# A change to a kernel

A Trainium2 kernel in Tile. Each change is traced through the code before it is run; then its result is given, and at the end why.

## The inputs

From the reference program:

~~~python
kernel_name = 'mk_cond_resid_d2_seqx_r2_b4e9fa'
~~~

The reference program's inputs, by name, type and shape:

~~~text
x: float32 [8, 512, 512]
cond_256: float32 [8, 128]
mask_SxS_bk1: bool [512, 512]
L0_cond_Wq: float32 [512, 512]
L0_cond_Wk: float32 [512, 512]
L0_cond_Wv: float32 [512, 512]
L0_cond_Wo: float32 [512, 512]
L0_cond_rms_scale: float32 [512]
L0_cond_Wc: float32 [1024, 128]
L0_cond_bc: float32 [1024]
L1_cond_q_right: float32 [4, 128]
L1_cond_spectral_gate: float32 [1, 1, 1, 128]
~~~

## The kernel

This version passes the check below. Lines that stand in the diff are not repeated here, as marked.

~~~python
from contextlib import ExitStack
import concourse.bass as bass
import concourse.tile as tile
from concourse import mybir
from concourse._compat import with_exitstack
F32 = mybir.dt.float32
FR = mybir.dt.float32r
I32 = mybir.dt.int32
U8 = mybir.dt.uint8
AF = mybir.ActivationFunctionType
ALU = mybir.AluOpType
AX = mybir.AxisListType
PSUM = bass.MemoryType.PSUM
DRAM = bass.MemoryType.DRAM
B, S, E, P = 8, 512, 512, 128
H, D = 16, 32
NC = E // P
KL = 128
K0 = S - KL
SCALE = D ** -0.5
# ... lines 21 to 30 stand in the diff
    rmsT = sb.tile([P, NC], F32, name="rmsT")
    nc.sync.dma_start(rmsT, rms)
    qrT = sb.tile([P, 4], F32, name="qrT")
    nc.sync.dma_start(qrT, qr)
    gateT = sb.tile([P, 1], F32, name="gateT")
    nc.sync.dma_start(gateT, gate)
    sl = sb.tile([P, B], F32, name="sl")
    nc.scalar.activation(sl, condT, AF.Exp, scale=-1.0)
    nc.vector.tensor_scalar_add(sl, sl, 1.0)
    nc.vector.reciprocal(sl, sl)
    nc.vector.tensor_mul(sl, sl, condT)
# ... lines 42 to 50 stand in the diff
    nn = sb.tile([P, 2], F32, name="nn")
    nc.vector.tensor_mul(sq, condT, condT)
    nc.vector.tensor_reduce(nn[:, 0:1], sq, AX.X, ALU.add)
    sq2 = sb.tile([P, 4], F32, name="sq2")
    nc.vector.tensor_mul(sq2, qrT, qrT)
    nc.vector.tensor_reduce(nn[:, 1:2], sq2, AX.X, ALU.add)
    nc.vector.tensor_scalar_add(nn, nn, 1.0e-8)
    rn = sb.tile([P, 2], F32, name="rn")
    tn = sb.tile([P, 2], F32, name="tn")
    nc.scalar.activation(rn, nn, AF.Ln)
    nc.scalar.activation(rn, rn, AF.Exp, scale=-0.5)
    for _ in range(2):
        nc.vector.tensor_mul(tn, rn, rn)
        nc.vector.tensor_mul(tn, tn, nn)
        nc.vector.tensor_scalar(tn, tn, -0.5, 1.5, ALU.mult, ALU.add)
        nc.vector.tensor_mul(rn, rn, tn)
    ql = sb.tile([P, 2, 4], F32, name="ql4")
    qq = sb.tile([P, 2, 4], F32, name="qr4")
    nc.vector.tensor_scalar(ql[:, 0, :], condT[:, 0:4], rn[:, 0:1], None, ALU.mult)
    nc.vector.tensor_scalar(ql[:, 1, :], ql[:, 0, :], -1.0, None, ALU.mult)
    nc.vector.tensor_scalar(qq[:, 0, :], qrT, rn[:, 1:2], None, ALU.mult)
    nc.vector.tensor_scalar(qq[:, 0, :], qq[:, 0, :], gateT, None, ALU.mult)
    nc.vector.tensor_scalar(qq[:, 1, :], qq[:, 0, :], -1.0, None, ALU.mult)
    left = [[(0, 0), (1, 1), (2, 1), (3, 1)], [(1, 0), (0, 0), (3, 1), (2, 0)],
            [(2, 0), (3, 0), (0, 0), (1, 1)], [(3, 0), (2, 1), (1, 0), (0, 0)]]
    right = [[(0, 0), (1, 0), (2, 0), (3, 0)], [(1, 1), (0, 0), (3, 1), (2, 0)],
             [(2, 1), (3, 0), (0, 0), (1, 1)], [(3, 1), (2, 1), (1, 0), (0, 0)]]
    lm = sb.tile([P, 4, 4], F32, name="lm")
    rm = sb.tile([P, 4, 4], F32, name="rm")
    for i in range(4):
        for j in range(4):
            c, s = left[i][j]
# ... lines 83 to 89 stand in the diff
        nc.vector.tensor_tensor(dst, lm[:, :, k:k + 1].to_broadcast([P, 4, 4]),
                                rm[:, k:k + 1, :].to_broadcast([P, 4, 4]), ALU.mult)
        if k:
# ... lines 93 to 99 stand in the diff
    nc.scalar.preload_act_table_set("natural_log_exp_and_others")
# ... lines 101 to 178 stand in the diff
        keep = ctx.enter_context(tc.tile_pool(name="keep", bufs=1))
# ... lines 180 to 206 stand in the diff
        for i in range(2):
# ... lines 208 to 410 stand in the diff
                for n, op in enumerate(ops):
# ... lines 412 to 441 stand in the diff
    ident, ones, eps, wb, mod, nm = shared
    with ExitStack() as ctx:
        sb = ctx.enter_context(tc.tile_pool(name="wsb", bufs=1))
        ps = ctx.enter_context(tc.tile_pool(name="wps", bufs=2, space=PSUM))
        w = {}
        for key, src in (("q", wq), ("k", wk), ("v", wv), ("o", wo)):
            w[key] = sb.tile([P, NC, E], F32, name=f"w_{key}")
            nc.sync.dma_start(w[key], src)
        mk = sb.tile([P, NC, S], U8, name="wmk")
        nc.sync.dma_start(mk, mask.rearrange("(c p) t -> p c t", p=P))
        mb = sb.tile([P, NC, S], F32, name="wmb")
        nc.vector.tensor_copy(mb, mk)
        nc.vector.tensor_scalar(mb, mb, NEG, None, ALU.mult)
        for b in range(B):
            x = sb.tile([P, NC, S], F32, name=f"wx{b}", tag="wx")
            nc.sync.dma_start(x, xT[b])
            qk = {}
            for key in ("q", "k"):
                t = qk[key] = sb.tile([P, NC, S], F32, name=f"w{key}T{b}", tag=f"w{key}T")
                for c in range(NC):
                    pp = ps.tile([P, S], F32, name=f"wp{key}{b}{c}", tag="pp")
                    for e in range(NC):
                        nc.tensor.matmul(pp, w[key][:, e, c * P:(c + 1) * P], x[:, e, :],
                                         start=(e == 0), stop=(e == NC - 1))
                    nc.scalar.copy(t[:, c, :], pp)
            v = sb.tile([P, NC, E], F32, name=f"wv{b}", tag="wvv")
            for c in range(NC):
                pp = ps.tile([P, E], F32, name=f"wpv{b}{c}", tag="pp")
                for e in range(NC):
                    nc.tensor.matmul(pp, x[:, e, c * P:(c + 1) * P], w["v"][:, e, :],
                                     start=(e == 0), stop=(e == NC - 1))
                nc.scalar.copy(v[:, c, :], pp)
            a = sb.tile([P, NC, S], F32, name=f"wa{b}", tag="wa")
            for h in range(H):
                c, r0 = h // 4, 32 * (h % 4)
                pt = sb.tile([P, NC, S], F32, name=f"wpt{b}{h}", tag="wpt", bufs=2)
                for sc in range(NC):
                    pss = ps.tile([P, S], F32, name=f"wps{b}{h}{sc}", tag="pm")
                    nc.tensor.matmul(pss, qk["q"][r0:r0 + 32, c, sc * P:(sc + 1) * P], qk["k"][r0:r0 + 32, c, :],
                                     start=True, stop=True, tile_position=(r0, 0))
                    s = sb.tile([P, S], F32, name=f"ws{b}{h}{sc}", tag="ws", bufs=2)
                    nc.vector.scalar_tensor_tensor(s, pss, SCALE, mb[:, sc, :], ALU.mult, ALU.add)
                    st = sb.tile([P, 3], F32, name=f"wst{b}{h}{sc}", tag="wst", bufs=2)
                    nc.vector.tensor_reduce(st[:, 0:1], s, AX.X, ALU.max)
                    nc.vector.tensor_scalar(st[:, 1:2], st[:, 0:1], 0.1 * NEG, -1.0, ALU.max, ALU.mult)
                    nc.scalar.activation(s, s, AF.Exp, bias=st[:, 1:2])
                    nc.vector.tensor_reduce(st[:, 2:3], s, AX.X, ALU.add)
                    nc.vector.reciprocal(st[:, 2:3], st[:, 2:3])
                    nc.vector.tensor_scalar(s, s, st[:, 2:3], -1.0, ALU.mult, ALU.mult)
                    ptr = ps.tile([P, NC, P], F32, name=f"wptr{b}{h}{sc}", tag="ps")
                    for kc in range(NC):
                        nc.tensor.transpose(ptr[:, kc, :], s[:, kc * P:(kc + 1) * P], ident)
                    nc.scalar.copy(pt[:, :, sc * P:(sc + 1) * P], ptr)
                pav = ps.tile([32, S], F32, name=f"wpav{b}{h}", tag="pav", bufs=1)
                for kc in range(NC):
                    nc.tensor.matmul(pav, v[:, kc, 32 * h:32 * h + 32], pt[:, kc, :],
                                     start=(kc == 0), stop=(kc == NC - 1))
                ah = sb.tile([32, S], F32, name=f"wah{b}{h}", tag="wah", bufs=2)
                nc.scalar.copy(ah, pav)
                nc.sync.dma_start(a[r0:r0 + 32, c, :], ah)
            ss = sb.tile([P, S], F32, name=f"wss{b}", tag="wss")
            os = []
            for oc in range(NC):
                pp = ps.tile([P, S], F32, name=f"wpo{b}{oc}", tag="pp")
                for e in range(NC):
                    nc.tensor.matmul(pp, w["o"][:, e, oc * P:(oc + 1) * P], a[:, e, :],
                                     start=(e == 0), stop=(e == NC - 1))
                o = sb.tile([P, S], F32, name=f"wo{b}{oc}", tag="wo", bufs=4)
                nc.scalar.copy(o, pp)
                os.append(o)
                if oc == 0:
                    nc.scalar.activation(ss, o, AF.Square)
                else:
# ... lines 515 to 525 stand in the diff
    import concourse.bacc as bacc
    from concourse.bass_utils import run_bass_kernel_spmd
    def lay(w):
        return np.asarray(w).T.reshape(NC, P, E).transpose(1, 0, 2)
    x = np.asarray(x)
    cst = np.zeros((P, 2 * P + 1), np.float32)
    cst[:, 0:P] = np.eye(P)
    cst[:, P:2 * P] = np.arange(1, P + 1)
    cst[:, 2 * P] = np.arange(1, P + 1)
    hot = np.zeros((8, 8, KL), np.float32)
    hot[np.arange(8), np.arange(8)] = -1.0
    host = {
        "xT": x.transpose(0, 2, 1).reshape(B, NC, P, S).transpose(0, 2, 1, 3),
        "xk": x[:, K0:, :],
        "cond": np.asarray(cond_256).T,
        "mask": np.asarray(mask_SxS_bk1),
        "wq": lay(L0_cond_Wq),
        "wk": lay(L0_cond_Wk),
        "wv": lay(L0_cond_Wv),
        "wo": lay(L0_cond_Wo),
        "rms": np.asarray(L0_cond_rms_scale).reshape(NC, P).T,
        "wc": np.asarray(L0_cond_Wc).T,
        "bc": np.asarray(L0_cond_bc).reshape(8, P).T,
        "qr": np.asarray(L1_cond_q_right).T,
        "gate": np.asarray(L1_cond_spectral_gate).reshape(1, P).T,
        "cst": cst,
        "hot": hot.reshape(8, 8 * KL),
    }
    nc = bacc.Bacc("TRN2", target_bir_lowering=False, num_devices=1)
    arrays, args = {}, []
    for name, a in host.items():
        a = np.ascontiguousarray(a)
# ... lines 558 to 564 stand in the diff
    return y.transpose(0, 3, 2, 1).reshape(B, S, E)
~~~

## The check

Each version is built for the chip and then run in the instruction-level simulator with its race detector on. The run must end, and the outputs must be finite and agree with the reference within bounds. A version can fail by a data race, a semaphore race, a deadlock, NaN or inf, wrong values, a read of memory that it has not written, or a refusal by the build. The simulator fills memory that was never written with NaN and refuses most reads of bytes that still belong to an earlier tile. Tile gives a tile its slot at its first write; tiles of one tag take their slots in the order in which the code first writes them, while other ready work may be reordered; a deadlock over slots is found when the kernel is built.

## Change 1, to the kernel above

~~~diff
--- before.py
+++ after.py
@@ -21,10 +21,11 @@
 NEG = -1.0e30
 def f32(ap):
     return ap.bitcast(F32)
-def small_constants(nc, cs, sb, ps, cond, rms, wc, bc, qr, gate):
+def small_constants(nc, new, sb, ps, params, wb, mod, nm):
+    cond, rms, wc, bc, qr, gate = params
     condT = sb.tile([P, B], F32, name="condT")
     nc.sync.dma_start(condT, cond)
-    wcT = sb.tile([P, 2 * E], F32, name="wcT")
+    wcT = new("qh", "wcT", F32, (P, 2 * E))
     nc.sync.dma_start(wcT, wc)
     bcT = sb.tile([P, 8], F32, name="bcT")
     nc.sync.dma_start(bcT, bc)
@@ -42,9 +43,7 @@
     pm = ps.tile([P, 8, B], F32, name="pm", tag="pp")
     for j in range(8):
         nc.tensor.matmul(pm[:, j, :], wcT[:, j * P:(j + 1) * P], sl, start=True, stop=True)
-    mod = cs.tile([P, 8, B], F32, name="mod")
     nc.vector.tensor_tensor(mod, pm, bcT.unsqueeze(2).to_broadcast([P, 8, B]), ALU.add)
-    wb = cs.tile([P, NC, B], F32, name="wb")
     nc.vector.tensor_scalar(wb, mod[:, 4:8, :], -1.0, -1.0, ALU.mult, ALU.add)
     nc.vector.tensor_tensor(wb, wb, rmsT.unsqueeze(2).to_broadcast([P, NC, B]), ALU.mult)
     sq = sb.tile([P, B], F32, name="sqq")
@@ -83,7 +82,6 @@
             nc.vector.tensor_copy(lm[:, i, j:j + 1], ql[:, s, c:c + 1])
             c, s = right[i][j]
             nc.vector.tensor_copy(rm[:, i, j:j + 1], qq[:, s, c:c + 1])
-    nm = cs.tile([P, 4, 4], F32, name="nm")
     tm = sb.tile([P, 4, 4], F32, name="tm")
     for k in range(4):
         dst = nm if k == 0 else tm
@@ -93,7 +91,6 @@
             nc.vector.tensor_add(nm, nm, tm)
     for i in range(4):
         nc.vector.tensor_scalar_add(nm[:, i, i:i + 1], nm[:, i, i:i + 1], 1.0)
-    return wb, mod, nm
 @with_exitstack
 def tile_kernel(ctx, tc, xT, xk, cond, mask, wq, wk, wv, wo, rms, wc, bc, qr, gate, cst, hot, yT):
     nc = tc.nc
@@ -101,78 +98,82 @@
     cs = ctx.enter_context(tc.tile_pool(name="cs", bufs=1))
     fi = cs.tile([1, 1], I32, name="fi")
     ident = cs.tile([P, P], F32, name="ident")
-    iota = cs.tile([P, P + 1], F32, name="iota")
-    nc.sync.dma_start(ident, cst[:, 0:P])
-    nc.sync.dma_start(iota, cst[:, P:2 * P + 1])
     ones = cs.tile([P, P], F32, name="ones")
     nc.vector.memset(ones, 1.0)
     eps = cs.tile([P, 1], F32, name="eps")
     nc.vector.memset(eps, 1.0e-6)
-    sel = cs.tile([P, P], F32, name="sel")
-    deadb = cs.tile([P, KL], F32, name="deadb")
-    with tc.tile_pool(name="pre", bufs=1) as sb, tc.tile_pool(name="pre_ps", bufs=1, space=PSUM) as ps:
-        wb, mod, nm = small_constants(nc, cs, sb, ps, cond, rms, wc, bc, qr, gate)
-        mk = sb.tile([P, NC, S], U8, name="mk")
+    wb = cs.tile([P, NC, B], F32, name="wb")
+    mod = cs.tile([P, 8, B], F32, name="mod")
+    nm = cs.tile([P, 4, 4], F32, name="nm")
+    shared = (ident, ones, eps, wb, mod, nm)
+    params = (cond, rms, wc, bc, qr, gate)
+    narrow_path(tc, xT, xk, mask, wq, wk, wv, wo, cst, hot, params, yT, shared, fi)
+    wide = nc.values_load(fi[0:1, 0:1], min_val=0, max_val=1 << 26)
+    with tc.If(wide > 0):
+        wide_path(tc, xT, mask, wq, wk, wv, wo, yT, shared)
+def read_mask(nc, new, sb, ps, mask, cst, ident, ones, fi, sel, deadb):
+    iota = new("v", "iota", F32, (P, P + 1))
+    m0 = new("mt", "m0", U8)
+    mc = sb.tile([P, 1], U8, name="mc")
+    nc.sync.dma_start(m0, mask[0:1, :].to_broadcast([P, S]))
+    nc.sync.dma_start(mc, mask[0:1, K0:S].rearrange("o t -> t o"))
+    nc.sync.dma_start(iota, cst[:, P:2 * P + 1])
+    nc.sync.dma_start(ident, cst[:, 0:P])
+    m0f = new("nw2", "m0f")
+    nc.vector.tensor_copy(m0f[:, K0:S], m0[:, K0:S])
+    nc.vector.tensor_copy(deadb, m0f[:, K0:S])
+    livec = sb.tile([P, 1], F32, name="livec")
+    nc.vector.tensor_copy(livec, mc)
+    fl = sb.tile([P, 4], F32, name="fl")
+    nc.vector.tensor_reduce(fl[:, 2:3], deadb, AX.X, ALU.min)
+    nc.vector.tensor_scalar(deadb, deadb, fl[:, 2:3], None, ALU.subtract)
+    nc.vector.tensor_scalar(livec, livec, fl[:, 2:3], -1.0, ALU.subtract, ALU.mult)
+    nc.vector.tensor_scalar(livec, livec, 1.0, None, ALU.add)
+    lv = new("nw", "lv", F32, (P, KL))
+    nc.vector.tensor_scalar(lv, deadb, -1.0, 1.0, ALU.mult, ALU.add)
+    nc.vector.tensor_mul(lv, lv, iota[:, 0:P])
+    nc.vector.tensor_reduce(fl[:, 3:4], lv, AX.X, ALU.max)
+    oh = sb.tile([P, 1], F32, name="oh")
+    nc.vector.tensor_mul(oh, livec, iota[:, P:P + 1])
+    nc.vector.tensor_tensor(oh, oh, fl[:, 3:4], ALU.is_equal)
+    nc.vector.tensor_scalar(sel, ident, livec, None, ALU.mult)
+    nc.vector.scalar_tensor_tensor(sel, deadb, oh, sel, ALU.mult, ALU.add)
+    def flag():
+        mk = new("nw2", "mk", U8, (P, NC, S))
         nc.sync.dma_start(mk, mask.rearrange("(c p) t -> p c t", p=P))
-        m0 = sb.tile([P, S], U8, name="m0")
-        nc.sync.dma_start(m0, mask[0:1, :].to_broadcast([P, S]))
-        mc = sb.tile([P, 1], U8, name="mc")
-        nc.sync.dma_start(mc, mask[0:1, K0:S].rearrange("o t -> t o"))
-        df = sb.tile([P, NC, S], F32, name="df")
-        nc.vector.tensor_tensor(df, mk, m0.unsqueeze(1).to_broadcast([P, NC, S]), ALU.not_equal)
-        fl = sb.tile([P, 2], F32, name="fl")
-        nc.vector.tensor_reduce(fl[:, 0:1], df.rearrange("p c t -> p (c t)"), AX.X, ALU.add)
-        m0f = sb.tile([P, S], F32, name="m0f")
-        nc.vector.tensor_copy(m0f, m0)
+        nc.vector.tensor_copy(m0f[:, 0:K0], m0[:, 0:K0])
         nc.vector.tensor_reduce(fl[:, 1:2], m0f[:, 0:K0], AX.X, ALU.add)
-        nc.vector.scalar_tensor_tensor(fl[:, 0:1], fl[:, 0:1], float(K0), fl[:, 1:2], ALU.add, ALU.subtract)
-        pf = ps.tile([1, 1], F32, name="pf")
-        nc.tensor.matmul(pf, fl[:, 0:1], ones[:, 0:1], start=True, stop=True)
+        nc.vector.tensor_scalar(fl[:, 2:3], fl[:, 2:3], float(K0), None, ALU.add)
+        nc.vector.tensor_tensor(fl[:, 2:3], fl[:, 2:3], fl[:, 1:2], ALU.subtract)
+        for c in range(NC):
+            df = new("nw", f"df{c}")
+            nc.vector.tensor_tensor(df, mk[:, c, :], m0, ALU.not_equal)
+            nc.vector.tensor_reduce(fl[:, 0:1], df, AX.X, ALU.add)
+            nc.vector.tensor_add(fl[:, 2:3], fl[:, 2:3], fl[:, 0:1])
+        pf = ps.tile([1, 1], F32, name="pf", tag="pp")
+        nc.tensor.matmul(pf, fl[:, 2:3], ones[:, 0:1], start=True, stop=True)
         nc.vector.tensor_copy(fi, pf)
-        nc.vector.tensor_copy(deadb, m0f[:, K0:S])
-        livec = sb.tile([P, 1], F32, name="livec")
-        nc.vector.tensor_copy(livec, mc)
-        nc.vector.tensor_scalar(livec, livec, -1.0, 1.0, ALU.mult, ALU.add)
-        lv = sb.tile([P, KL], F32, name="lv")
-        nc.vector.tensor_scalar(lv, deadb, -1.0, 1.0, ALU.mult, ALU.add)
-        nc.vector.tensor_mul(lv, lv, iota[:, 0:P])
-        top = sb.tile([P, 1], F32, name="top")
-        nc.vector.tensor_reduce(top, lv, AX.X, ALU.max)
-        oh = sb.tile([P, 1], F32, name="oh")
-        nc.vector.tensor_mul(oh, livec, iota[:, P:P + 1])
-        nc.vector.tensor_tensor(oh, oh, top, ALU.is_equal)
-        nc.vector.tensor_scalar(sel, ident, livec, None, ALU.mult)
-        nc.vector.scalar_tensor_tensor(sel, deadb, oh, sel, ALU.mult, ALU.add)
-    wide = nc.values_load(fi[0:1, 0:1], min_val=0, max_val=1 << 26)
-    shared = (ident, ones, eps, wb, mod, nm)
-    with tc.If(wide < 1) as branch:
-        narrow_path(tc, xT, xk, wq, wk, wv, wo, hot, yT, shared, sel, deadb)
-    with branch.Else():
-        wide_path(tc, xT, mask, wq, wk, wv, wo, yT, shared)
-def finish_rstd(nc, pool, ps, ssq, ones, eps):
+    return flag
+def finish_rstd(nc, ps, ssq, v, r, ones, eps, eng):
     pss = ps.tile([P, S], F32, name="pss", tag="pp")
     nc.tensor.matmul(pss, ones, ssq, start=True, stop=True)
-    v = pool.tile([P, S], F32, name="v_ms", tag="nw", bufs=2)
     nc.scalar.activation(v, pss, AF.Identity, bias=eps, scale=1.0 / E)
-    r = pool.tile([P, S], F32, name="rstd", tag="rstd")
     nc.scalar.activation(r, v, AF.Ln)
     nc.scalar.activation(r, r, AF.Exp, scale=-0.5)
-    nc.gpsimd.tensor_tensor(v, v, r, ALU.mult)
-    nc.gpsimd.tensor_tensor(v, v, r, ALU.mult)
-    nc.gpsimd.tensor_scalar(v, v, -0.5, 1.5, ALU.mult, ALU.add)
-    nc.gpsimd.tensor_tensor(r, r, v, ALU.mult)
-    return r
+    eng.tensor_tensor(v, v, r, ALU.mult)
+    eng.tensor_tensor(v, v, r, ALU.mult)
+    eng.tensor_scalar(v, v, -0.5, 1.5, ALU.mult, ALU.add)
+    eng.tensor_tensor(r, r, v, ALU.mult)
 def finish_x1(nc, o, r, x, b, c, wb, mod):
     nc.vector.tensor_tensor(o, o, r, ALU.mult)
     nc.scalar.activation(o, o, AF.Identity, bias=mod[:, c, b:b + 1], scale=wb[:, c, b:b + 1])
     nc.gpsimd.tensor_tensor(o, o, x, ALU.add)
-def finish_y(nc, pool, x1, b, i, nm, yT):
-    y = pool.tile([P, S], F32, name=f"y{b}_{i}", tag="y", bufs=2)
-    nc.vector.tensor_scalar(y, x1[0], nm[:, i, 0:1], None, ALU.mult)
+def finish_y(nc, y, x1, b, i, nm, yT):
+    nc.scalar.activation(y, x1[0], AF.Copy, scale=nm[:, i, 0:1])
     for j in range(1, NC):
         nc.vector.scalar_tensor_tensor(y, x1[j], nm[:, i, j:j + 1], y, ALU.mult, ALU.add)
     nc.sync.dma_start(yT[b, :, i, :], y)
-def narrow_path(tc, xT, xk, wq, wk, wv, wo, hot, yT, shared, sel, deadb):
+def narrow_path(tc, xT, xk, mask, wq, wk, wv, wo, cst, hot, params, yT, shared, fi):
     nc = tc.nc
     ident, ones, eps, wb, mod, nm = shared
     with ExitStack() as ctx:
@@ -180,27 +181,82 @@
         sb = ctx.enter_context(tc.tile_pool(name="sb", bufs=1))
         dr = ctx.enter_context(tc.tile_pool(name="dr", bufs=1, space=DRAM))
         ps = ctx.enter_context(tc.tile_pool(name="ps", bufs=2, space=PSUM))
+        BUFS = {"raw": 3, "a": 14, "wq": 16, "qh": 2, "ql": 1, "xh": 6, "xl": 6, "o": 8, "p": 6, "y": 2,
+                "nw": 2, "nw2": 2, "v": 2, "xres": 2, "mt": 1, "mx": 2, "ss": 1, "rstd": 1}
+        def new(tag, name, dt=F32, shape=(P, S)):
+            return sb.tile(list(shape), dt, name=name, tag=tag, bufs=BUFS[tag])
+        qst = [keep.tile([P, 4, 2, S], FR, name=f"qst{i}") for i in range(2)]
+        kst = [keep.tile([P, 4, 2, KL], FR, name=f"kst{i}") for i in range(2)]
+        kbd = [keep.tile([P, 2, 4, KL], FR, name=f"kbd{i}") for i in range(2)]
+        sel = keep.tile([P, P], F32, name="sel")
+        deadb = keep.tile([P, KL], F32, name="deadb")
         kd = [dr.tile([B, NC, P, KL], F32, name=f"kd{i}") for i in range(2)]
         vd = dr.tile([B, P, E], F32, name="vd")
         split = {}
-        def load_split(key, w, tag, eng):
-            hi, lo = [], []
+        flag = read_mask(nc, new, keep, ps, mask, cst, ident, ones, fi, sel, deadb)
+        def load_split(key, w, tag, engs):
+            split[key] = ([], [])
             for c in range(NC):
-                raw = sb.tile([P, E], F32, name=f"raw_{key}{c}", tag="raw", bufs=2)
+                raw = new("raw", f"raw_{key}{c}")
                 nc.sync.dma_start(raw, w[:, c, :])
-                h = sb.tile([P, E], FR, name=f"{key}h{c}", tag=tag, bufs=16)
-                l = sb.tile([P, E], FR, name=f"{key}l{c}", tag=tag, bufs=16)
+                h = new(tag, f"{key}h{c}", FR)
+                l = new(tag, f"{key}l{c}", FR)
                 nc.scalar.copy(h, raw)
-                eng.tensor_tensor(l, raw, f32(h), ALU.subtract)
-                hi.append(h)
-                lo.append(l)
-            split[key] = (hi, lo)
-        qst = [keep.tile([P, 4, 2, S], FR, name=f"qst{i}") for i in range(2)]
-        kst = [keep.tile([P, 4, 2, KL], FR, name=f"kst{i}") for i in range(2)]
-        kbd = [keep.tile([P, 2, 4, KL], FR, name=f"kbd{i}") for i in range(2)]
-        hotf = sb.tile([8, 8 * KL], F32, name="hotf", tag="qh", bufs=2)
-        hotr = sb.tile([8, 8 * KL], FR, name="hotr", tag="qh", bufs=2)
-        biasr = sb.tile([1, KL], FR, name="biasr", tag="nw", bufs=2)
+                engs[c % len(engs)].tensor_tensor(l, raw, f32(h), ALU.subtract)
+                split[key][0].append(h)
+                split[key][1].append(l)
+        GB = 4
+        xr = {}
+        xks = {}
+        def load_xk(g):
+            for i in range(GB):
+                xr[g, i] = new("o", f"xr{g}{i}")
+                nc.sync.dma_start(xr[g, i], xk[g * GB + i])
+        def gather(g):
+            for e in range(NC):
+                h = new("xh", f"xkh{g}{e}", FR, (P, GB, KL))
+                l = new("xl", f"xkl{g}{e}", FR, (P, GB, KL))
+                pg = ps.tile([P, GB, KL], F32, name=f"pg{g}{e}", tag="pp")
+                for i in range(GB):
+                    nc.tensor.matmul(pg[:, i, :], xr[g, i][:, e * P:(e + 1) * P], sel, start=True, stop=True)
+                nc.scalar.copy(h, pg)
+                nc.vector.tensor_tensor(l, pg, f32(h), ALU.subtract)
+                xks[g, e] = (h, l)
+        def passes(key, x, e):
+            (h, l), (xh, xl) = (split[key][0][e], split[key][1][e]), x
+            return (h, xh), (l, xh), (h, xl)
+        def keys_of(g):
+            for c in range(NC):
+                pk = ps.tile([P, GB, KL], F32, name=f"pk{g}{c}", tag="pm" if c % 2 else "ps")
+                for e in range(NC):
+                    for n, (w, x) in enumerate(passes("k", xks[g, e], e)):
+                        nc.tensor.matmul(pk, w[:, c * P:(c + 1) * P], x,
+                                         start=(e == 0 and n == 0), stop=(e == NC - 1 and n == 2))
+                kh = new("p", f"kh{g}{c}", FR, (P, GB, KL))
+                kl = new("p", f"kl{g}{c}", FR, (P, GB, KL))
+                nc.scalar.copy(kh, pk)
+                nc.vector.tensor_tensor(kl, pk, f32(kh), ALU.subtract)
+                for n, t in enumerate((kh, kl)):
+                    nc.sync.dma_start(kd[n][g * GB:(g + 1) * GB, c].rearrange("b p t -> p b t"), f32(t))
+        def values_of(g):
+            for i in range(GB):
+                pv = ps.tile([P, E], F32, name=f"pv{g}{i}", tag="pp")
+                for e in range(NC):
+                    for n, (w, x) in enumerate(passes("v", xks[g, e], e)):
+                        nc.tensor.matmul(pv, x[:, i, :], w,
+                                         start=(e == 0 and n == 0), stop=(e == NC - 1 and n == 2))
+                vs = new("y", f"vs{g}{i}")
+                nc.scalar.copy(vs, pv)
+                nc.sync.dma_start(vd[g * GB + i], vs)
+        load_xk(0)
+        load_split("k", wk, "a", [nc.gpsimd, nc.vector])
+        gather(0)
+        load_split("v", wv, "a", [nc.gpsimd, nc.vector])
+        load_xk(1)
+        keys_of(0)
+        hotf = new("qh", "hotf", F32, (8, 8 * KL))
+        hotr = new("qh", "hotr", FR, (8, 8 * KL))
+        biasr = new("rstd", "biasr", FR, (1, KL))
         nc.sync.dma_start(hotf, hot)
         nc.scalar.copy(hotr, hotf)
         nc.scalar.activation(biasr, deadb[0:1, :], AF.Copy, scale=NEG)
@@ -208,203 +264,146 @@
             nc.vector.memset(f32(qst[i][96:128]), 1.0)
             nc.gpsimd.memset(f32(kbd[i]), 0.0)
             nc.sync.dma_start(f32(kst[i][96:104]).rearrange("p h c k -> p (h c k)"), f32(hotr))
-            for j in range(8):
-                nc.sync.dma_start(f32(kst[i][104:105, j // 2, j % 2, :]), f32(biasr))
-        load_split("k", wk, "a", nc.gpsimd)
-        load_split("v", wv, "a", nc.vector)
-        GB = 4
-        for g in range(B // GB):
-            xh = [sb.tile([P, GB, KL], FR, name=f"xkh{g}{e}", tag="xh", bufs=4) for e in range(NC)]
-            xl = [sb.tile([P, GB, KL], FR, name=f"xkl{g}{e}", tag="xl", bufs=4) for e in range(NC)]
-            xr = []
-            for i in range(GB):
-                t = sb.tile([P, E], F32, name=f"xr{g}{i}", tag="o", bufs=8)
-                nc.sync.dma_start(t, xk[g * GB + i])
-                xr.append(t)
-            for e in range(NC):
-                pg = ps.tile([P, GB, KL], F32, name=f"pg{g}{e}", tag="pp")
-                for i in range(GB):
-                    nc.tensor.matmul(pg[:, i, :], xr[i][:, e * P:(e + 1) * P], sel, start=True, stop=True)
-                nc.scalar.copy(xh[e], pg)
-                nc.vector.tensor_tensor(xl[e], pg, f32(xh[e]), ALU.subtract)
-            def passes(wkey, e):
-                h, l = split[wkey]
-                return ((h[e], xh[e]), (l[e], xh[e]), (h[e], xl[e]))
-            for c in range(NC):
-                pk = ps.tile([P, GB, KL], F32, name=f"pk{g}{c}", tag="pp")
-                for e in range(NC):
-                    for n, (w, x) in enumerate(passes("k", e)):
-                        nc.tensor.matmul(pk, w[:, c * P:(c + 1) * P], x,
-                                         start=(e == 0 and n == 0), stop=(e == NC - 1 and n == 2))
-                kh = sb.tile([P, GB, KL], FR, name=f"kh{g}{c}", tag="p", bufs=6)
-                kl = sb.tile([P, GB, KL], FR, name=f"kl{g}{c}", tag="p", bufs=6)
-                nc.scalar.copy(kh, pk)
-                nc.vector.tensor_tensor(kl, pk, f32(kh), ALU.subtract)
-                for n, t in enumerate((kh, kl)):
-                    nc.sync.dma_start(kd[n][g * GB:(g + 1) * GB, c].rearrange("b p t -> p b t"), f32(t))
-            for i in range(GB):
-                pv = ps.tile([P, E], F32, name=f"pv{g}{i}", tag="pp")
-                for e in range(NC):
-                    for n, (w, x) in enumerate(passes("v", e)):
-                        nc.tensor.matmul(pv, x[:, i, :], w,
-                                         start=(e == 0 and n == 0), stop=(e == NC - 1 and n == 2))
-                vs = sb.tile([P, E], F32, name=f"vs{g}{i}", tag="y", bufs=2)
-                nc.scalar.copy(vs, pv)
-                nc.sync.dma_start(vd[g * GB + i], vs)
-        load_split("q", wq, "wq", nc.gpsimd)
-        load_split("o", wo, "wq", nc.vector)
+            nc.sync.dma_start(f32(kst[i][104:105]).rearrange("p h c k -> p (h c) k"),
+                              f32(biasr).unsqueeze(1).to_broadcast([1, 8, KL]))
+        values_of(0)
+        gather(1)
+        keys_of(1)
+        values_of(1)
+        load_split("q", wq, "wq", [nc.gpsimd, nc.vector])
+        flag()
+        small_constants(nc, new, keep, ps, params, wb, mod, nm)
+        load_split("o", wo, "wq", [nc.gpsimd, nc.vector])
         NS = B * NC
-        x_split, q_pair, q_sum, p_of, v_of, a_of, o_of, fin = {}, {}, {}, {}, {}, {}, {}, {}
+        x_split, q_pair, q_max, p_of, v_of, a_of, o_of, ssum, x_res, rs = {}, {}, {}, {}, {}, {}, {}, {}, {}, {}
+        po_of = {}
         def split_x(b, e):
-            raw = sb.tile([P, S], F32, name=f"xraw{b}_{e}", tag="raw", bufs=2)
+            raw = new("raw", f"xraw{b}_{e}")
             nc.sync.dma_start(raw, xT[b, :, e, :])
-            h = sb.tile([P, S], FR, name=f"xh{b}_{e}", tag="xh", bufs=4)
-            l = sb.tile([P, S], FR, name=f"xl{b}_{e}", tag="xl", bufs=4)
+            h = new("xh", f"xh{b}_{e}", FR)
+            l = new("xl", f"xl{b}_{e}", FR)
             nc.scalar.copy(h, raw)
             nc.gpsimd.tensor_tensor(l, raw, f32(h), ALU.subtract)
             x_split[b, e] = (h, l)
         def load_keys(p):
-            b, c0 = p // 2, 2 * (p % 2)
-            i = p % 2
+            b, c0, i = p // 2, 2 * (p % 2), p % 2
             for n, src in enumerate((0, 0, 1)):
                 for cc in range(2):
                     nc.sync.dma_start(f32(kst[i][32 * n:32 * n + 32, :, cc, :]),
                                       kd[src][b, c0 + cc].rearrange("(h d) t -> d h t", d=D))
         def load_diagonals(p):
-            b, c0 = p // 2, 2 * (p % 2)
-            i = p % 2
+            b, c0, i = p // 2, 2 * (p % 2), p % 2
             for h in range(4):
                 nc.sync.dma_start(f32(kbd[i][32 * h:32 * h + 32, :, h, :]),
                                   kd[0][b, c0:c0 + 2, 32 * h:32 * h + 32, :].rearrange("c d t -> d c t"))
+        def load_values(b):
+            v_of[b] = new("v", f"v{b}")
+            nc.sync.dma_start(v_of[b], vd[b])
         def q_ops(g):
             b, c = divmod(g, NC)
             p, cc = divmod(g, 2)
-            ops = []
             if cc == 0:
-                q_pair[p] = (sb.tile([P, 2, S], FR, name=f"qh{p}", tag="qh", bufs=2),
-                             sb.tile([P, 2, S], FR, name=f"ql{p}", tag="ql", bufs=1))
+                q_pair[p] = (new("qh", f"qh{p}", FR, (P, 2, S)), new("ql", f"ql{p}", FR, (P, 2, S)))
             pq = ps.tile([P, S], F32, name=f"pq{g}", tag="pp")
-            wh, wl = split["q"]
             def mm(e, n):
-                def go():
-                    if c == 0 and n == 0:
-                        split_x(b, e)
-                    xh, xl = x_split[b, e]
-                    w, x = ((wh[e], xh), (wl[e], xh), (wh[e], xl))[n]
-                    nc.tensor.matmul(pq, w[:, c * P:(c + 1) * P], x,
-                                     start=(e == 0 and n == 0), stop=(e == NC - 1 and n == 2))
-                return go
-            def fin_q():
+                w, x = passes("q", x_split[b, e], e)[n]
+                nc.tensor.matmul(pq, w[:, c * P:(c + 1) * P], x,
+                                 start=(e == 0 and n == 0), stop=(e == NC - 1 and n == 2))
+            def end():
                 qh, ql = q_pair[p]
                 nc.scalar.copy(qh[:, cc, :], pq)
                 nc.vector.tensor_tensor(ql[:, cc, :], pq, f32(qh[:, cc, :]), ALU.subtract)
-            for e in range(NC):
-                for n in range(3):
-                    ops.append(mm(e, n))
-            ops.append(fin_q)
-            return ops
+            return [lambda e=e, n=n: mm(e, n) for e in range(NC) for n in range(3)] + [end]
         def stack_q(p):
             qh, ql = q_pair[p]
-            for h in range(4):
-                for n, t in enumerate((qh, ql, qh)):
+            for n, t in enumerate((qh, ql, qh)):
+                for h in range(4):
                     nc.sync.dma_start(f32(qst[p % 2][32 * n:32 * n + 32, h, :, :]), f32(t[32 * h:32 * h + 32, :, :]))
         def max_ops(g):
             p, cc = divmod(g, 2)
             if cc == 0:
-                q_sum[p] = sb.tile([P, NC, 4, 2], F32, name=f"mx{p}", tag="mx", bufs=2)
-            mx = q_sum[p]
+                q_max[p] = new("mx", f"mx{p}", F32, (P, NC, 4, 2))
+            mx = q_max[p]
             def one(sc):
-                def go():
-                    pm = ps.tile([P, 4, KL], F32, name=f"pm{g}_{sc}", tag="pm")
-                    nc.tensor.matmul(pm, q_pair[p][0][:, cc, sc * P:(sc + 1) * P], kbd[p % 2][:, cc, :, :],
-                                     start=True, stop=True)
-                    nc.vector.tensor_reduce(mx[:, sc, :, cc], pm, AX.X, ALU.max)
-                return go
-            return [one(sc) for sc in range(NC)]
-        def tr_ops(p):
-            def go():
-                mx = q_sum[p]
-                pt = ps.tile([8, S], F32, name=f"pt{p}", tag="pm")
-                for sc in range(NC):
-                    nc.tensor.transpose(pt[:, sc * P:(sc + 1) * P], mx[:, sc].rearrange("p h c -> p (h c)"), ident)
-                mt = sb.tile([8, S], FR, name=f"mt{p}", tag="mt", bufs=1)
-                nc.scalar.copy(mt, pt)
-                nc.sync.dma_start(f32(qst[p % 2][96:104]).rearrange("p h c s -> p (h c) s"),
-                                  f32(mt).unsqueeze(1).to_broadcast([8, 8, S]))
-            return [go]
+                pm = ps.tile([P, 4, KL], F32, name=f"pm{g}_{sc}", tag="pm")
+                nc.tensor.matmul(pm, q_pair[p][0][:, cc, sc * P:(sc + 1) * P], kbd[p % 2][:, cc, :, :],
+                                 start=True, stop=True)
+                nc.vector.tensor_reduce(mx[:, sc, :, cc], pm, AX.X, ALU.max)
+            return [lambda sc=sc: one(sc) for sc in range(NC)]
+        def stack_max(p):
+            mx = q_max[p]
+            pt = ps.tile([8, S], F32, name=f"pt{p}", tag="pm")
+            for sc in range(NC):
+                nc.tensor.transpose(pt[:, sc * P:(sc + 1) * P], mx[:, sc].rearrange("p h c -> p (h c)"), ident)
+            mt = new("mt", f"mt{p}", FR, (8, S))
+            nc.scalar.copy(mt, pt)
+            nc.sync.dma_start(f32(qst[p % 2][96:104]).rearrange("p h c s -> p (h c) s"),
+                              f32(mt).unsqueeze(1).to_broadcast([8, 8, S]))
         def st_ops(g):
             p, cc = divmod(g, 2)
             p_of[g] = []
             def one(h):
-                def go():
-                    pst = ps.tile([P, S], F32, name=f"pst{g}_{h}", tag="ps")
-                    nc.tensor.matmul(pst, kst[p % 2][0:105, h, cc, :], qst[p % 2][0:105, h, cc, :],
-                                     start=True, stop=True)
-                    pr = sb.tile([P, S], F32, name=f"p{g}_{h}", tag="p", bufs=6)
-                    nc.scalar.activation(pr, pst, AF.Exp, scale=SCALE)
-                    p_of[g].append(pr)
-                return go
-            return [one(h) for h in range(4)]
-        def av_ops(g):
+                pst = ps.tile([P, S], F32, name=f"pst{g}_{h}", tag="ps")
+                nc.tensor.matmul(pst, kst[p % 2][0:105, h, cc, :], qst[p % 2][0:105, h, cc, :],
+                                 start=True, stop=True)
+                pr = new("p", f"p{g}_{h}")
+                nc.scalar.activation(pr, pst, AF.Exp, scale=SCALE)
+                p_of[g].append(pr)
+            return [lambda h=h: one(h) for h in range(4)]
+        def av(g):
             b, c = divmod(g, NC)
-            def go():
-                if c == 0:
-                    v_of[b] = sb.tile([P, E], F32, name=f"v{b}", tag="v", bufs=2)
-                    nc.sync.dma_start(v_of[b], vd[b])
-                pav = ps.tile([P, S], F32, name=f"pav{g}", tag="pav", bufs=1)
-                psm = ps.tile([P, S], F32, name=f"psm{g}", tag="psm", bufs=1)
-                for h in range(4):
-                    nc.tensor.matmul(psm[32 * h:32 * h + 32, :], ones[:, 0:32], p_of[g][h], start=True, stop=True,
-                                     tile_position=(0, 32 * h))
-                for h in range(4):
-                    nc.tensor.matmul(pav[32 * h:32 * h + 32, :], v_of[b][:, c * P + 32 * h:c * P + 32 * h + 32],
-                                     p_of[g][h], start=True, stop=True, tile_position=(0, 32 * h))
-                r = sb.tile([P, S], F32, name=f"r{g}", tag="nw", bufs=2)
-                t = sb.tile([P, S], F32, name=f"t{g}", tag="nw2", bufs=2)
-                nc.scalar.activation(r, psm, AF.Ln)
-                nc.scalar.activation(r, r, AF.Exp, scale=-1.0)
-                nc.vector.tensor_tensor(t, psm, r, ALU.mult)
-                nc.vector.scalar_tensor_tensor(r, t, 2.0, r, ALU.subtract, ALU.mult)
-                nc.vector.tensor_tensor(t, pav, r, ALU.mult)
-                ah = sb.tile([P, S], FR, name=f"ah{g}", tag="a", bufs=16)
-                al = sb.tile([P, S], FR, name=f"al{g}", tag="a", bufs=16)
-                nc.gpsimd.tensor_scalar(ah, t, 1.0, 0.0, ALU.mult, ALU.add)
-                nc.gpsimd.tensor_tensor(al, t, f32(ah), ALU.subtract)
-                a_of[g] = (ah, al)
-            return [go]
+            pav = ps.tile([P, S], F32, name=f"pav{g}", tag="pav", bufs=1)
+            psm = ps.tile([P, S], F32, name=f"psm{g}", tag="psm", bufs=1)
+            for h in range(4):
+                nc.tensor.matmul(psm[32 * h:32 * h + 32, :], ones[:, 0:32], p_of[g][h], start=True, stop=True,
+                                 tile_position=(0, 32 * h))
+            for h in range(4):
+                nc.tensor.matmul(pav[32 * h:32 * h + 32, :], v_of[b][:, c * P + 32 * h:c * P + 32 * h + 32],
+                                 p_of[g][h], start=True, stop=True, tile_position=(0, 32 * h))
+            r = new("nw", f"r{g}")
+            t = new("nw2", f"t{g}")
+            nc.scalar.activation(r, psm, AF.Ln)
+            nc.scalar.activation(r, r, AF.Exp, scale=-1.0)
+            nc.vector.tensor_tensor(t, psm, r, ALU.mult)
+            nc.vector.scalar_tensor_tensor(r, t, 2.0, r, ALU.subtract, ALU.mult)
+            nc.vector.tensor_tensor(t, pav, r, ALU.mult)
+            ah = new("a", f"ah{g}", FR)
+            al = new("a", f"al{g}", FR)
+            nc.gpsimd.tensor_scalar(ah, t, 1.0, 0.0, ALU.mult, ALU.add)
+            nc.gpsimd.tensor_tensor(al, t, f32(ah), ALU.subtract)
+            a_of[g] = (ah, al)
+        def wo_mm(b, oc, e, n):
+            if (b, oc) not in po_of:
+                tag = "pp" if b < B - 1 or oc > 1 else "pm"
+                po_of[b, oc] = ps.tile([P, S], F32, name=f"po{b}_{oc}", tag=tag)
+            w, a = passes("o", a_of[b * NC + e], e)[n]
+            nc.tensor.matmul(po_of[b, oc], w[:, oc * P:(oc + 1) * P], a,
+                             start=(e == 0 and n == 0), stop=(e == NC - 1 and n == 2))
+        def wo_end(b, oc):
+            po = po_of[b, oc]
+            o = o_of[b, oc] = new("o", f"o{b}_{oc}")
+            nc.scalar.copy(o, po)
+            if oc == 0:
+                ssum[b] = new("ss", f"ss{b}")
+                nc.scalar.activation(ssum[b], po, AF.Square)
+            else:
+                q = new("nw", f"sq{b}_{oc}")
+                nc.scalar.activation(q, po, AF.Square)
+                nc.gpsimd.tensor_tensor(ssum[b], ssum[b], q, ALU.add)
         def wo_ops(b, oc):
-            po = ps.tile([P, S], F32, name=f"po{b}_{oc}", tag="pp")
-            wh, wl = split["o"]
-            def mm(e, n):
-                def go():
-                    ah, al = a_of[b * NC + e]
-                    w, a = ((wh[e], ah), (wl[e], ah), (wh[e], al))[n]
-                    nc.tensor.matmul(po, w[:, oc * P:(oc + 1) * P], a,
-                                     start=(e == 0 and n == 0), stop=(e == NC - 1 and n == 2))
-                return go
-            def end():
-                o = sb.tile([P, S], F32, name=f"o{b}_{oc}", tag="o", bufs=8)
-                nc.scalar.copy(o, po)
-                o_of[b, oc] = o
-                if oc == 0:
-                    q = sb.tile([P, S], F32, name=f"ss{b}", tag="ss", bufs=1)
-                    fin[b] = q
-                    nc.scalar.activation(q, o, AF.Square)
-                else:
-                    q = sb.tile([P, S], F32, name=f"sq{b}_{oc}", tag="sq", bufs=1)
-                    nc.scalar.activation(q, o, AF.Square)
-                    nc.gpsimd.tensor_tensor(fin[b], fin[b], q, ALU.add)
-            return [mm(e, n) for e in range(NC) for n in range(3)] + [end]
-        def end_ops(b, i):
-            def first():
-                r = finish_rstd(nc, sb, ps, fin[b], ones, eps)
-                for c in range(NC):
-                    x = sb.tile([P, S], F32, name=f"xres{b}_{c}", tag="xres", bufs=2)
-                    nc.sync.dma_start(x, xT[b, :, c, :])
-                    finish_x1(nc, o_of[b, c], r, x, b, c, wb, mod)
-            def out():
-                finish_y(nc, sb, [o_of[b, c] for c in range(NC)], b, i, nm, yT)
-            return ([first] if i == 0 else []) + [out]
+            return ([lambda e=e, n=n: wo_mm(b, oc, e, n) for e in range(NC) for n in range(3)]
+                    + [lambda: wo_end(b, oc)])
+        def rstd_of(b):
+            rs[b] = new("rstd", f"rstd{b}")
+            finish_rstd(nc, ps, ssum[b], new("nw", f"v{b}"), rs[b], ones, eps,
+                        nc.gpsimd if b < B - 1 else nc.vector)
+        def load_res(b, c):
+            x_res[b, c] = new("xres", f"xres{b}_{c}")
+            nc.sync.dma_start(x_res[b, c], xT[b, :, c, :])
+        def x1(b, c):
+            finish_x1(nc, o_of[b, c], rs[b], x_res[b, c], b, c, wb, mod)
+        def y_out(b, i):
+            finish_y(nc, new("y", f"y{b}_{i}"), [o_of[b, c] for c in range(NC)], b, i, nm, yT)
         def spread(streams):
             at = []
             for k, (ops, lo, hi) in enumerate(streams):
@@ -412,30 +411,48 @@
                     at.append((lo + (hi - lo) * (n + 0.5) / len(ops), k, n, op))
             for _, _, _, op in sorted(at, key=lambda t: t[:3]):
                 op()
+        def at_batch(g, lag):
+            b, i = divmod(g - lag, NC)
+            return (b, i) if 0 <= b < B else (None, i)
+        for e in range(NC):
+            split_x(0, e)
         for g in range(-4, NS + 12):
             st = []
+            pr, odd = divmod(g, 2)
+            b, i = at_batch(g, 0)
             if 0 <= g - 1 < NS:
-                st.append((av_ops(g - 1), 0.0, 0.1))
-            if g % 2 == 0 and 0 <= g // 2 + 2 < NS // 2:
-                st.append(([lambda p=g // 2 + 2: load_diagonals(p)], 0.0, 0.05))
-            if g % 2 == 0 and 0 <= g // 2 + 1 < NS // 2:
-                st.append(([lambda p=g // 2 + 1: load_keys(p)], 0.0, 0.05))
-            if g % 2 == 1 and 0 <= (g + 3) // 2 < NS // 2:
-                st.append(([lambda p=(g + 3) // 2: stack_q(p)], 1.0, 1.0))
+                st.append(([lambda: av(g - 1)], 0.0, 0.1))
+            if not odd and 0 <= pr + 2 < NS // 2:
+                st.append(([lambda: load_diagonals(pr + 2)], 0.0, 0.05))
+            if not odd and 0 <= pr + 1 < NS // 2:
+                st.append(([lambda: load_keys(pr + 1)], 0.0, 0.05))
+            if odd and 0 <= pr + 1 < NS // 2:
+                st.append(([lambda: stack_max(pr + 1)], 0.0, 0.1))
             if 0 <= g + 4 < NS:
                 st.append((q_ops(g + 4), 0.05, 0.6))
-            if g % 2 == 1 and 0 <= (g + 1) // 2 < NS // 2:
-                st.append((tr_ops((g + 1) // 2), 0.0, 0.1))
+            b, i = at_batch(g, -5)
+            if b is not None and i == 0 and b > 0:
+                st.append(([lambda e=e: split_x(b, e) for e in range(NC)], 0.0, 0.7))
+            b2, i = at_batch(g, -1)
+            if b2 is not None and i == 0:
+                st.append(([lambda: load_values(b2)], 0.5, 0.6))
+            if odd and 0 <= pr + 2 < NS // 2:
+                st.append(([lambda: stack_q(pr + 2)], 1.0, 1.0))
             if 0 <= g < NS:
                 st.append((st_ops(g), 0.05, 0.95))
             if 0 <= g + 3 < NS:
                 st.append((max_ops(g + 3), 0.1, 1.0))
-            b, oc = divmod(g - 5, NC)
-            if 0 <= b < B:
-                st.append((wo_ops(b, oc), 0.4, 1.0))
-            b, i = divmod(g - 9, NC)
-            if 0 <= b < B:
-                st.append((end_ops(b, i), 0.0, 0.9))
+            b3, i3 = at_batch(g, 5)
+            if b3 is not None:
+                st.append((wo_ops(b3, i3), 0.4, 1.0))
+            b4, i4 = at_batch(g, 9)
+            if b4 is not None:
+                ops = {0: [lambda: load_res(b4, 0), lambda: load_res(b4, 1), lambda: rstd_of(b4),
+                           lambda: x1(b4, 0), lambda: load_res(b4, 2), lambda: x1(b4, 1), lambda: load_res(b4, 3)],
+                       1: [lambda: x1(b4, 2), lambda: x1(b4, 3), lambda: y_out(b4, 0)],
+                       2: [lambda: y_out(b4, 1), lambda: y_out(b4, 2)],
+                       3: [lambda: y_out(b4, 3)]}[i4]
+                st.append((ops, 0.0, 0.9))
             spread(st)
 def wide_path(tc, xT, mask, wq, wk, wv, wo, yT, shared):
     nc = tc.nc
@@ -515,11 +532,13 @@
                     q = sb.tile([P, S], F32, name=f"wsq{b}{oc}", tag="wsq")
                     nc.scalar.activation(q, o, AF.Square)
                     nc.vector.tensor_add(ss, ss, q)
-            r = finish_rstd(nc, sb, ps, ss, ones, eps)
+            v = sb.tile([P, S], F32, name=f"wms{b}", tag="wsq")
+            r = sb.tile([P, S], F32, name=f"wr{b}", tag="wr")
+            finish_rstd(nc, ps, ss, v, r, ones, eps, nc.vector)
             for c in range(NC):
                 finish_x1(nc, os[c], r, x[:, c, :], b, c, wb, mod)
             for i in range(NC):
-                finish_y(nc, sb, os, b, i, nm, yT)
+                finish_y(nc, sb.tile([P, S], F32, name=f"wy{b}{i}", tag="wy", bufs=2), os, b, i, nm, yT)
 def kernel(x, cond_256, mask_SxS_bk1, L0_cond_Wq, L0_cond_Wk, L0_cond_Wv, L0_cond_Wo, L0_cond_rms_scale,
            L0_cond_Wc, L0_cond_bc, L1_cond_q_right, L1_cond_spectral_gate):
     import numpy as np
@@ -558,7 +577,7 @@
         arrays[f"in_{name}"] = a
         args.append(nc.dram_tensor(f"in_{name}", a.shape, mybir.dt.from_np(a.dtype), kind="ExternalInput").ap())
     args.append(nc.dram_tensor("out_y", (B, P, NC, S), F32, kind="ExternalOutput").ap())
-    with tile.TileContext(nc) as tc:
+    with tile.TileContext(nc, schedule_with_timeline_sim=True) as tc:
         tile_kernel(tc, *args)
     r = run_bass_kernel_spmd(nc, [arrays], core_ids=[0])
     y = np.asarray(r.results[0]["out_y"])
~~~

### Trace

**1. Hunks in order.**
- `small_constants`: takes `new`, `params`, `wb, mod, nm`; `wcT` moves to tag `qh`; the other small tiles go to pool `keep`.
- `tile_kernel`: the `pre` pools go; `narrow_path` runs unconditionally, then `wide_path` runs under `tc.If(wide > 0)`.
- `read_mask` is new: `iota` in tag `v`, `m0` in `mt`, `m0f` and `mk` in `nw2`, `lv` and `df` in `nw`, `pf` in PSUM tag `pp`. It returns `flag`.
- `finish_rstd` takes its tiles and an engine, and `finish_y` its tile. `finish_y` starts with an ACT Copy.
- `narrow_path` setup: a `BUFS` table (`raw` 2→3, `a` 16→14, `xh` and `xl` 4→6). Loads are reordered: k, gather(0), v, keys_of(0), values_of(0), gather(1), keys_of(1), values_of(1). `pk` moves to tags `pm`/`ps`.
- Main loop: prefetched `split_x`, `load_values`, `load_res`; `wo_mm` picks tag `pp` or `pm`; closures become lambdas.
- `wide_path`: tags `wsq`, `wr`, `wy`. `TileContext` gets `schedule_with_timeline_sim=True`.

**2. Is the mask arithmetic equivalent?** `fl[:,2:3]` is the minimum of the last 128 mask values. With min 0, `deadb` is unchanged and `livec = (mc-0)*-1+1`, as before. `sel` is again `ident*livec + deadb*oh`. The flag is min + 384 − sum(m0[0:384]) + the mismatches over four chunks. With a first part all 1 and equal rows it is 0. With every key dead, min is 1 and the sum over 128 partitions is 128, so the wide path runs. `m0f[:, 0:K0]` is written in `flag` before it is reduced. `fi` is written before `values_load`. The values agree.

**3. Is each moved name written before it is read?** `ident` is DMAed in `read_mask` before `sel` reads it. `deadb` is complete before `biasr` reads it. `wb`, `mod` and `nm` are filled by `small_constants` before the loop's `x1` and `y_out`. `wcT` fits `qh`: 1024×4 = 4096 bytes, the same as `[2,512]` fp32. `mk` is 4×512 = 2048 bytes, which fits `nw2`. These close.

**4. Does SBUF still fit?** The trimming of `a` suggests a tight total, so the bytes per partition are added.
- `sb`: raw 6144, a 28672, wq 32768, qh 8192, ql 4096, xh 12288, xl 12288, o 16384, p 12288, y 4096, nw 4096, nw2 4096, v 4096, xres 4096, mt 2048, mx 256, ss 2048, rstd 2048. Sum 160000.
- `keep`: qst 32768, kst 8192, kbd 8192, sel and deadb 1024, small tiles padded to 32 bytes about 736. Sum 50912.
- `cs`: fi 32, ident 512, ones 512, eps 32, wb 128, mod 256, nm 64. Sum 1536.

The total is 212448. The Trainium skill's SBUF page gives about 208 KiB usable, 212992 bytes. That leaves a few hundred bytes, so it fits narrowly unless hidden constants are larger than that.

**5. PSUM.** pp 2, pm 2, ps 2, pav 1 and psm 1 make 8 banks. `pf`, `pm` (8×8 fp32), `pg` and `pk` (4×128 fp32) each fit one bank.

**6. Do 14 slots of `a` carry the setup weights?** `load_split` makes, per chunk, `h = new(tag, ...)` and `l = new(tag, ...)`.
- Key k takes kh0, kl0, …, kh3, kl3: 8 slots.
- Key v takes vh0, vl0, vh1, vl1, vh2, vl2: slots 9 to 14.
- vh3, the 15th tile, is first written by `nc.scalar.copy(h, raw)` and needs the slot of an earlier tile. Every earlier tile must finish all its readers first.

The k weights are read by `passes("k", xks[g, e], e)` in keys_of(0) and also in keys_of(1). The earliest a k weight can be released is therefore after some keys_of(1) matmuls. vh0 to vh2 are read until values_of(1), later still.

**7. Can keys_of(1) run before vh3 exists?** Its first matmul reads `xks[1, 0]`, written by gather(1) from `pg10`, tag `pp`, two buffers. In the code's order of tag `pp`, the tiles after pg03 are pv00, pv01, pv02, pv03, and then pg10. keys_of(0) uses `pm` and `ps`, so it does not disturb this order.
- pv00 and pv01 take both slots with their e=0 matmuls.
- pv02 needs pv00 or pv01 released. Each is read by `nc.scalar.copy(vs, pv)` after its e=3 matmuls, `passes("v", xks[g, e], e)` with e=3. Those read vh3 and vl3.
- pg10 must follow pv03's first write.

So gather(1) waits on pv00 or pv01, each of which waits on vh3, which waits on the release of kh0. kh0's last readers are in keys_of(1), which waits on gather(1). That is a closed cycle.

**8. Can reordering open the cycle?** A scheduler may pull ready work ahead, such as the e=0 matmuls of keys_of(1) for c=0..3, since `pm` and `ps` give four banks. Those still need `xks[1,0]`, hence pg10, hence the `pp` turn behind pv00 to pv03. First writes within a tag follow code order, so no ready instruction breaks it. A second loop exists too: `xh` has 6 slots, and gather(1) for e=2 needs xkh00, which values_of(0) reads until its end. The earlier code had 16 slots of `a`, exactly 8+8, and never met this.

**9. Remaining places.** In the loop, av(4b+7) needs the slots of batch b's first `a` pair while wo_ops(b, 3) comes later in the code. Those matmuls may be pulled ahead, so this is only a possible strain. The lambdas read `g`, `pr`, `b`, `b2` and `b4` inside the same iteration's `spread(st)`. `b` is last set by `at_batch(g, -5)`, which is what `split_x(b, e)` wants. `finish_y`'s Copy with a `[P,1]` scale matches ACTIVATE's pointer operand. `kst[104:105]` receives 8×128 values from a broadcast source, and a repeated source is allowed. Narrow and wide both write `yT`; the tile layer tracks that dependence.

**10. Weighing.** The cycle of steps 6 to 8 rests on counts (16 weight tiles, 14 slots, two `pp` banks) and on the code order of first writes within a tag, and holds on every schedule. It would be met at build time, before any simulation. The narrow space margin is the only rival and appears to fit. The forecast is a deadlock over slots.

Verdict before the run: it deadlocks (chance of passing: 4 in 100).

### Result

The version deadlocked.

~~~text
DeadlockException: Deadlock detected!
Tile xres0_2_1821 (needed by I-1822, InstDMACopy from kernel.py::402) is waiting for a slot of tag 'xres' of pool 'sb' (bufs=2); all of that tag's slots are held by xres0_0_1772, xres0_1_1781.
Tile vh3_204 (needed by I-206, InstTensorCopy from kernel.py::204) is waiting for a slot of tag 'a' of pool 'sb' (bufs=14); all of that tag's slots are held by kh0_126, kh1_132, kh2_138, kh3_144, kl0_127, kl1_133, kl2_139, kl3_145, vh0_186, vh1_192, vh2_198, vl0_187, vl1_193, vl2_199.
Tile pv02_338 (needed by I-339, InstMatmult from kernel.py::246) is waiting for a slot of tag 'pp' of pool 'ps' (bufs=2); all of that tag's slots are held by pv00_306, pv01_322.
Tile xraw0_2_733 (needed by I-734, InstDMACopy from kernel.py::282) is waiting for a slot of tag 'raw' of pool 'sb' (bufs=3); all of that tag's slots are held by raw_v3_202, xraw0_0_721, xraw0_1_727.
If the tiles on a line above must be live at the same time, raise bufs= for their tag or give some of them another tag.
  line 580, in kernel: with tile.TileContext(nc, schedule_with_timeline_sim=True) as tc:
~~~

## Trying a fix

Steps 6 to 8 found this cycle. The message's vh3_204 waits for one of 14 slots of `a`, all held by kh0 to kl3 and vh0 to vl2; pv02_338 waits behind pv00 and pv01 in `pp`. The v weights need slots outside `a`.

~~~diff
--- before.py
+++ after.py
@@ -252,5 +252,5 @@
         load_split("k", wk, "a", [nc.gpsimd, nc.vector])
         gather(0)
-        load_split("v", wv, "a", [nc.gpsimd, nc.vector])
+        load_split("v", wv, "wq", [nc.gpsimd, nc.vector])
         load_xk(1)
         keys_of(0)
~~~

The k weights take 8 of 14 slots of `a`, and v and q fill the 16 of `wq`. The o weights wait for values_of(1), which needs neither q nor o, so the cycle opens without added bytes. The eighth `a` pair of the loop still waits for matmuls of wo_ops(b, 3) that come later in the code, but nothing these need waits for that pair. The narrow space margin and hidden value or race faults remain; passing is likelier than not. Chance of passing: 80 in 100.

The patched version passed the check.

The run confirms that the slot cycle is gone and that the space holds; the patched version was not run on a chip. The patch cures the fault for the check: k keeps 8 slots of `a`, and v and q take the 16 of `wq`. It gives up the free `wq` slots that the o weights had, so these now wait for the v weights. The sentence "The v weights need slots outside `a`" is too strong: the code suggests `wq` for the k weights, with v left in `a`, as another place to mend, untried.

## Why change 1 failed

The rule that decides the case, first writes of a tag in code order, is stated with the check. It keeps `pg10` behind the tiles of `values_of(0)` in `pp`, whatever other ready work moves ahead. Before the change `bufs=16` on tag `a` protected these lines: it held exactly the 8 + 8 weight tiles.

On a chip. The build stops while the instructions are being ordered, so no program exists and nothing reaches a chip.

The trace in hindsight. The forecast of a deadlock was right, and steps 6 and 7 decided it. Two side statements are too strong. Step 6 says "Every earlier tile must finish all its readers first", but one released slot is enough for `vh3`. Step 8 calls the `xh` limit a second loop, but in `keys_of(1)` only the e=0 matmuls read `kh0`. Those need `xks[1, 0]` and not the tiles of e=2, and the four banks of `pm` and `ps` let them run for all four c. The `xh` limit alone therefore does not hold `kh0`; the `pp` order of step 7 closes the cycle. The patched version keeps the slot counts and sizes of step 4, so its pass settles the space doubt. It also keeps the possible strain of step 9, `av(4b+7)` against `wo_ops(b, 3)`, and passes with it.

To carry over. When a change cuts a tag's `bufs` or reorders the phases that read its tiles, count the tiles live at once, then follow the first one without a slot through the code order of the other tags, those in PSUM included, to see whether the release it needs lies behind it.
